# A change to a kernel

A Trainium2 kernel in raw Bass. Each change is traced through the code before it is run; then its result is given, and at the end why.

## The inputs

The reference program's inputs, by name, type and shape:

~~~text
L0_attn_hidden_states: float32 [1, 2048, 128]
L0_attn_w_attn: float32 [128, 384]
L0_attn_b_attn: float32 [384]
L0_attn_w_proj: float32 [128, 128]
L0_attn_b_proj: float32 [128]
L0_ffn_w_gate: float32 [352, 128]
L0_ffn_w_up: float32 [352, 128]
L0_ffn_w_down: float32 [128, 352]
~~~

## The kernel

This version passes the check below. Parts that the changes do not touch are left out, as marked.

~~~python
from contextlib import ExitStack
import concourse.bass as bass
from concourse import mybir
F32 = mybir.dt.float32
BF16 = mybir.dt.bfloat16
I32 = mybir.dt.int32
ALU = mybir.AluOpType
ACT = mybir.ActivationFunctionType
AX_X = mybir.AxisListType.X
P = 128
S, D = 2048, 128
NT = S // P
NH = 16
HD = D // NH
SCALE = float(HD) ** -0.5
GQ = 512
NG = S // GQ
TPG = GQ // P
NQ = NH // 4
PARTS = 3
ROWS = PARTS * PARTS * HD
ROWS_PAD = 96
MROW = ROWS_PAD
K_MAX, K_ST = ROWS_PAD, P
F = 352
BLK = 16
FCH = [(0, 128), (128, 128), (256, 96)]
XW = S + 6 * P + F
SC_COLS = 35
W_PIECES = [4, 5, 6]
X_PIECES = [0, 1, 2, 3]
PIECES = {n: (S + 3 * P * k, (3 * P, 3 * P, F)[k]) for k, n in enumerate(W_PIECES)}
PIECES.update({n: (S - GQ * (k + 1), GQ) for k, n in enumerate(X_PIECES)})
VC = HD + 1
SLOTS = 8
BANKS = 7
OUT_BANK = 7
WARM = 20
NEG = -1e30
EPS = 1e-5
BELOW_TIE = 1.0 - 3 * 2.0 ** -23
EXPONENT = 0x7F800000
ROUND = 1.5 * 2.0 ** 22
CHUNKS = [3, 2, 1, 0]
GROUPS = [3, 2, 0, 1]
TILES = [TPG * g + a for g in GROUPS for a in range(TPG)]
FIRST_LEAD = 74
SOON, SOON_MORE = 32, 24
FFN_AT, FFN_GAP = 150, 118
CHUNK_AT = [0, 0, 2, 60]
FP4_RANK = 6.5
DIST_RANK, V_RANK, SEL_RANK, SCALE_RANK = 8, 8, 4.3, 4.5
HELD_RANK, HELD_FREE = 5.5, 3
SILU_STAGES, FP4_STAGES = 9, 6
MAX_AHEAD, EXP_AHEAD, VEC_AHEAD = 3, 2, 3
POOL_QUEUE, LAST_QUEUE = 3800, 1500
MROWS = 3
FILL = 200
WEIGHTS_AT = 62000
SEEN = 60
PV_SWITCH = 310
ROWS_COPY, ROWS_ISSUE = 560, 620
PE_COL, PE_DRAIN = 1 / 2.4, 165
ACT_COL, ACT_START, ACT_DRAIN = 0.834, 50, 120
VEC_COL, VEC_START, VEC_DRAIN = 1.042, 64, 88
POOL_COL, POOL_START = 2.04, 220
DMA_ROWS, DMA_LATE_ROWS, DMA_HEADS, DMA_CHUNK, DMA_NEXT = 6000, 4500, 8000, 20000, 13000
ROWS_BY_ACT, OUT_SLACK = 5, 3000
def plan():
    units = [(g, hq) for g in GROUPS for hq in range(NQ)]
    steps = [(u, b) for u, (g, _) in enumerate(units) for b in reversed(range(TPG * g, NT))]
    blocks = [min(b - TPG * units[u][0] + 1, TPG) for u, b in steps]
    first_step = {u: min(s for s, (v, _) in enumerate(steps) if v == u) for u in range(len(units))}
    last_step = {u: max(s for s, (v, _) in enumerate(steps) if v == u) for u in range(len(units))}
    unit_work = [4 * sum(blocks[first_step[u]:last_step[u] + 1]) for u in range(len(units))]
    total = sum(unit_work)
    queues = {e: {} for e in ("PE", "ACT", "DVE", "POOL")}
    def add(engine, item, took, drain, needs, at=0, rank=2):
        queues[engine].setdefault(item[0], []).append((item, took, drain, needs, at, rank))
    def pe(item, columns, needs, **more):
        add("PE", item, columns * PE_COL + 15, PE_DRAIN, needs, **more)
    def act(item, columns, needs, n=1, **more):
        add("ACT", item, n * (ACT_START + ACT_COL * columns), ACT_DRAIN, needs, **more)
    def vec(item, columns, needs, **more):
        add("DVE", item, VEC_START + VEC_COL * columns, VEC_DRAIN, needs, **more)
    def pool(item, took, needs, **more):
        add("POOL", item, took, 0, needs, **more)
    add("DVE", ("inv",), 2150, 100, [], rank=0)
    add("DVE", ("kfill", 0), 1750, 100, [], rank=0)
    add("ACT", ("qzero", 0), 2700, 200, [("ACT", ("sqrt", 0))], rank=0)
    pool(("consts",), 11500, [], rank=0)
    for ci in range(NG):
        at = CHUNK_AT[ci]
        first = [("ACT", ("sel", 1, 3))]
        add("DVE", ("stats", ci), 1450, 100, [("DMA", ("x", ci))] + ([("DVE", ("rest", 1, 1))] if ci else []), rank=1)
        if ci in (0, NG - 1):
            add("ACT", ("sqrt", ci), 200, 100, [("DVE", ("stats", ci))], rank=0)
        if ci < 2:
            add("DVE", ("scale", ci), (2800, 800)[ci], 100, [("ACT", ("sqrt", NG - 1 if ci else 0))], rank=1)
        if ci:
            pool(("scale", ci), 2600, [("DVE", ("scale", 1))], rank=2)
        pe(("xnT", ci), 8 * P, [("POOL" if ci else "DVE", ("scale", ci))], rank=1)
        act(("xnT", ci), GQ, [("PE", ("xnT", ci))], rank=1)
        for t in range(2):
            pe(("qk", ci, t), 4 * GQ, [("ACT", ("xnT", ci))], at=at, rank=1)
            act(("qf", ci, t), GQ * 1.2, [("PE", ("qk", ci, t))] + ([("DMA", ("parts", ci - 1, t))] + first if ci else []),
                n=2 if ci else 1, rank=1)
            if ci == 0:
                vec(("rest", t, 0), GQ, [("ACT", ("qf", ci, t))], rank=0)
                vec(("rest", t, 1), GQ, [("ACT", ("p2", ci, t))], rank=0)
            else:
                pool(("split", 2 * ci + t, 0), 1300, [("ACT", ("qf", ci, t))], rank=0)
                pool(("split", 2 * ci + t, 1), 1300, [("ACT", ("p2", ci, t))], rank=0)
            act(("p2", ci, t), GQ, [("DVE", ("rest", t, 0)) if ci == 0 else ("POOL", ("split", 2 * ci + t, 0))], rank=1)
        pe(("v", ci), 4 * GQ, [("ACT", ("xnT", ci))] + first, at=at, rank=V_RANK)
        act(("v", ci), P, [("PE", ("v", ci))], n=4, rank=3)
        if ci:
            for part in range(4):
                if ci == 1:
                    add("ACT", ("qzero", 1, part), 920, 200, first, at=at, rank=4)
# ... lines 121 to 132 left out
    for n in range(len(PIECES)):
        for k in range(FP4_STAGES):
            needs = [("DVE", ("fp4", n, k - 1))] if k else [
                ("PE", ("xnT", X_PIECES.index(n))) if n in X_PIECES else ("DMA", ("weights",))]
            needs += [("DVE", ("rest", 1, 1))] if n == k == 0 else []
            needs += [("POOL", ("fp4", n - 1, 1))] if k == 5 and n else []
# ... lines 139 to 143 left out
    for m in range(3):
        pe(("wT", m), 6 * P, [("POOL", ("fp4", W_PIECES[-1], 2))], rank=3)
        act(("wT", m), F, [("PE", ("wT", m))], rank=2)
    for k in range(NG):
        pe(("xqT", k), 8 * P, [("POOL", ("fp4", X_PIECES[k], 2)), ("PE", ("v", k)), ("PE", ("qk", k, 1))], rank=3)
        act(("xqT", k), GQ, [("PE", ("xqT", k))], rank=2)
    for u, (g, hq) in enumerate(units):
        for a, j in sorted(((a, j) for a in range(TPG) for j in range(4)), key=lambda o: o[1] if u == 0 else 0):
            if True:
                for c in range(g, NG):
                    n = GQ - P * a if c == g else GQ
                    item = ("max", u, a, j, c)
                    h = 4 * hq + j
                    if g == GROUPS[0]:
                        needs = [("DVE", ("sel", 0, h)), ("ACT", ("sel", 1, h))] if hq == 0 else [
                            ("DMA", ("heads", 0 if hq == 1 else 1))]
# ... lines 160 to 175 left out
    for e in range(4 * len(steps)):
# ... lines 177 to 179 left out
        needs = [("DMA", ("rows", u))]
        if units[u][0] == GROUPS[0]:
            needs += [("ACT", ("dist", NG - 1))] if e == 0 else []
        pe(("st", e), n + (P if b < TPG * units[u][0] + TPG else 0), needs, rank=6)
        act(("st", e), n, [("PE", ("st", e))], rank=5)
    for s, (u, b) in enumerate(steps):
        needs = [("any", ("weigh", 4 * s + j)) for j in range(4)] + [("ACT", ("v", CHUNKS.index(b // TPG)))]
        if s == first_step[u] and u:
# ... lines 188 to 204 left out
        at = FFN_AT + FFN_GAP * i
# ... lines 206 to 224 left out
    def lead_at(work):
        for (x0, y0), (x1, y1) in zip(corners, corners[1:]):
            if work <= x1:
                return y0 + (y1 - y0) * (work - x0) / (x1 - x0)
        return total
    orders = {e: [] for e in queues}
    clock = {e: 800.0 for e in queues}
    seen = {("DMA", ("x", ci)): 4750 + 700 * ci for ci in range(NG)}
    seen[("DMA", ("hankel",))] = 25000
    seen[("DMA", ("weights",))] = WEIGHTS_AT
    pair_vec, weighed_by = {}, {}
    late = []
# ... lines 237 to 259 left out
    def free_banks(now):
        return [b for b in range(BANKS) if holder[b] is None or (released(holder[b]) or 1e12) <= now]
    def ready(engine, head, now):
        item, _, _, needs, at, _ = head
        if work["st"] < at:
            return None
        last = 0.0
        for e, o in needs:
            when = seen.get((weighed_by.get(o[1]) if e == "any" else e, o))
            if when is None:
                return None
            last = max(last, when)
        return last
# ... lines 273 to 299 left out
    def take(engine, head, now):
# ... lines 301 to 345 left out
        seen[(engine, item)] = end
# ... lines 347 to 355 left out
        if kind == "split" and item[2] == 1:
            ci, t = item[1] // 2, item[1] % 2
            seen[("DMA", ("parts", ci, t))] = end + 4000
            if t:
# ... lines 360 to 362 left out
                for gi in range(1, NG):
                    if GROUPS[gi] == CHUNKS[ci] and gi == 1:
                        seen[("DMA", ("q", gi))] = end + DMA_CHUNK
        if engine == "PE" and kind == "st" and item[1] % 4 == 3:
# ... lines 367 to 383 left out
        engine = min(busy, key=lambda e: clock[e])
# ... lines 385 to 415 left out
def build(nc, x, w_attn, b_attn, w_proj, b_proj, w_gate, w_up, w_down, out):
    units, steps, orders, pair_vec, bank_of, prior = plan()
    max_no = {o: n for n, o in enumerate(o for o in orders["PE"] if o[0] == "max")}
    sel_no = {o: n for n, o in enumerate(o for o in orders["PE"] if o[0] == "sel")}
    step_no = {s: n for n, s in enumerate(steps)}
    last_max = {u: max(n for o, n in max_no.items() if o[1] == u) for u in range(len(units))}
    def before(o, kind):
        return sum(1 for p in orders["DVE"][:orders["DVE"].index(o)] if p[0] == kind)
    def weighed(n, vec):
        return sum(1 for v in pair_vec[:n] if v == vec)
    def heads_weighed(n):
        return sum(1 for e in range(n) if pair_vec[e // 2])
    def parts_of(u):
        g, hq = units[u]
        return g, hq, len(range(g, NG))
    with ExitStack() as ctx:
        def sb(name, shape, dt):
            return ctx.enter_context(nc.sbuf_tensor(name, shape, dt))
        def sem(name):
            return ctx.enter_context(nc.semaphore(name))
        psum = ctx.enter_context(nc.psum_tensor("psum", [P, 8, 512], F32))
        xin = sb("xin", [P, NT, D], F32)
        xw = sb("xw", [P, XW], F32)
        ring = sb("ring", [P, SLOTS, 2, GQ], F32)
        ring_flat = ring[:].rearrange("p a b c -> p (a b c)")
        kop = sb("kop", [P, NH, S], BF16)
        qop = sb("qop", [P, 2, NH, GQ], BF16)
        fbuf = xw[:, 0:4 * F].rearrange("p (k f) -> p k f", k=4)
        dist = sb("dist", [P, S], F32)
        invd = sb("invd", [P, S // P + 1], F32)
        vaug = sb("vaug", [P, NT, VC * NH + 32 - VC], F32)
        xnT = sb("xnT", [P, S], F32)
        xqT = xnT
        att = xw[:, S:S + GQ].rearrange("p (t d) -> p t d", d=D)
        attT = xw[:, S + GQ:S + 2 * GQ]
        rz = sb("rz", [P, TPG, 4], F32)
        osb = sb("osb", [P, 2, GQ], F32)
        hT = sb("hT", [P, 2, 3, P], F32)
        qx = hT[:].rearrange("p a m n -> p (a m n)")
        wa = sb("wa", [P, 3 * D], F32)
        wp = sb("wp", [P, D], F32)
        wgT = sb("wgT", [P, F], F32)
        wuT = sb("wuT", [P, F], F32)
        wdT = sb("wdT", [P, 3, D], F32)
        bqk = sb("bqk", [P, 2], F32)
        bv = sb("bv", [P, 1], F32)
        krow = sb("krow", [P, 1], F32)
        krow2 = sb("krow2", [P, 1], F32)
# ... lines 464 to 484 left out
        inv_dram = nc.dram_tensor("inv_dram", [P * (S // P + 1)], F32, kind="Internal").ap()
        parts_dram = nc.dram_tensor("parts_dram", [2, NG, PARTS, HD, NH, GQ], BF16, kind="Internal").ap()
        x_loaded = [sem(f"x_loaded{c}") for c in range(NG)]
        wa_loaded = sem("wa_loaded")
        w_loaded = sem("w_loaded")
        zeroed = sem("zeroed")
        hankel_loaded = sem("hankel_loaded")
        dist_psum = sem("dist_psum")
# ... lines 493 to 514 left out
        krow_seq = sem("krow_seq")
        krow_ready = sem("krow_ready")
# ... lines 517 to 527 left out
        scales_zeroed = sem("scales_zeroed")
        late_loaded = sem("late_loaded")
        heads_loaded = [sem(f"heads_loaded{i}") for i in range(2)]
        next_loaded = sem("next_loaded")
        bn_seq = sem("bn_seq")
        parts_stored = [sem(f"parts_stored{n}") for n in range(2 * NG)]
        vones_ready = sem("vones_ready")
        kop_loaded = [sem(f"kop_loaded{c}") for c in range(NG)]
        qop_loaded = [sem(f"qop_loaded{c}") for c in range(NG)]
# ... lines 537 to 578 left out
        def head(e):
            u, b = steps[e // 4]
            d = b - TPG * units[u][0]
            return u, b, d, P * min(d + 1, TPG)
        def bank(*o):
            return psum[:, bank_of[o], :]
        def gate_of(i):
            return bank("gate", i)[:, 0:F]
        def famax_of(i):
            return bank("gate", i)[:, F:F + F // BLK]
        def down_of(i):
            return bank("gate", i)[:, 0:D]
        x_t = x[0].rearrange("(t p) d -> p t d", p=P)
        out_t = out[0].rearrange("(t p) d -> p t d", p=P)
        N_W = 6
        first_keys = slice(GQ * CHUNKS[0], GQ * (CHUNKS[0] + 1))
        def rest(t):
            return qc[t][:]
        def load_k(sp, c, h0, h1, signal):
            for i in range(PARTS):
                r = PARTS * HD * i
                sp.dma_start(kop[r:r + PARTS * HD, h0:h1, GQ * c:GQ * (c + 1)],
                             parts_dram[1, c, :, :, h0:h1].rearrange("j d h n -> (j d) h n")).then_inc(signal, 16)
        def load_q(sp, gi, h0, h1, signal):
            for i in range(PARTS):
                r = PARTS * HD * i
                part_i = parts_dram[0, GROUPS[gi], i:i + 1, :, h0:h1].rearrange("i d h n -> i d (h n)")
                sp.dma_start(qop[r:r + PARTS * HD, gi % 2, h0:h1, :].rearrange("p h n -> p (h n)"),
                             part_i.to_broadcast([PARTS, HD, (h1 - h0) * GQ])).then_inc(signal, 16)
        def load_rows(queue, u):
            hq = parts_of(u)[1]
            for i in range(PARTS):
                queue.dma_start(qop[MROW + i:MROW + i + 1, u // NQ % 2, 4 * hq:4 * hq + 4, :],
                                mrow[4 * i:4 * i + 4, u % MROWS, :]).then_inc(mrow_loaded[u % MROWS], 16)
        def slot(p):
            return ring[:, p % SLOTS]
        def weights(d, n):
            return dist[:, S - P - P * d:S - P - P * d + n]
        def bank_free_for(engine, *o):
            if prior[o] is None:
                return
            kind, which = prior[o][0:2]
            if kind == "max":
                engine.wait_ge(max_used, max_no[prior[o]] + 1)
            elif kind == "st" and pair_vec[which // 2]:
                engine.wait_ge(weighed_vec, heads_weighed(which + 1))
            elif kind == "st":
                engine.wait_ge(exp_done, which + 1)
            elif kind == "c4":
                engine.wait_ge(round_ready, which + 1)
            elif kind == "sel":
                engine.wait_ge((sel_q_ready, sel_k_ready)[which], prior[o][2] + 1)
            elif kind == "xnT":
                engine.wait_ge(xnT_ready, which + 1)
            elif kind == "qk" and which == 0:
                engine.wait_ge(part3_vec, prior[o][2] + 1)
            elif kind == "qk":
                engine.wait_ge(copy_ready, 2 * which + prior[o][2] - 1)
            elif kind == "v":
                engine.wait_ge(v_ready, which + 1)
            elif kind == "dist":
                engine.wait_ge(dist_ready, which + 1)
            elif kind == "rows":
                engine.wait_ge(mT_ready, which + 1)
            elif kind == "close":
                engine.wait_ge(att_ready, which + 1)
            elif kind == "turn":
                engine.wait_ge(attT_ready, which + 1)
            elif kind == "wT":
                engine.wait_ge(wT_ready, which + 1)
            elif kind == "xqT":
                engine.wait_ge(xqT_ready, which + 1)
            elif kind == "up":
                engine.wait_ge(up_copied, which + 1)
            elif kind == "gate":
                engine.wait_ge(down_used, which + 1)
            elif kind == "project":
                engine.wait_ge(fin_ready, which + 1)
            else:
                raise ValueError(kind)
        @block.sync
        def _(sp):
            for c in CHUNKS:
                sp.dma_start(xin[:, TPG * c:TPG * (c + 1), :], x_t[:, TPG * c:TPG * (c + 1), :]
                             ).then_inc(x_loaded[c], 16)
            sp.wait_ge(inv_ready, 1)
            sp.dma_start(inv_dram.rearrange("(p n) -> p n", p=P), invd[:]).then_inc(inv_stored, 16)
            sp.wait_ge(inv_stored, 16)
            sp.dma_start(hankel, bass.AP(inv_dram.tensor, 0, [[1, P], [1, S]])).then_inc(hankel_loaded, 16)
            for ci, c in enumerate(CHUNKS):
                h0 = 4 if ci == 0 else 0
                for i in range(PARTS):
                    for t in range(2):
                        n = 2 * ci + t
                        if i < 2:
                            sp.wait_ge((part1_ready, part2_ready)[i], n + 1)
                        elif ci == 0:
                            sp.wait_ge(part3_vec, t + 1)
                        else:
                            sp.wait_ge(part3_pool, n - 1)
                        sp.dma_start(parts_dram[t, c, i, :, h0:].rearrange("d h n -> h d n"),
                                     qpart[HD * h0:, t, i]).then_inc(parts_stored[n], 16)
                sp.wait_ge(parts_stored[2 * ci], 16 * PARTS)
                sp.wait_ge(parts_stored[2 * ci + 1], 16 * PARTS)
                if ci == 0:
                    sp.wait_ge(k_filled_vec, 1)
                    sp.wait_ge(q_zeroed, 1)
                    for part, (h0, h1) in enumerate(((4, 8), (8, NH))):
                        load_q(sp, 0, h0, h1, heads_loaded[part])
                        load_k(sp, c, h0, h1, heads_loaded[part])
                else:
                    sp.wait_ge(k_filled_act, 4 * ci)
                    if c == GROUPS[1]:
                        sp.wait_ge(q_zeroed, 5)
                        load_q(sp, 1, 0, 4, next_loaded)
                        load_k(sp, c, 0, 4, next_loaded)
                        load_q(sp, 1, 4, NH, qop_loaded[c])
                        load_k(sp, c, 4, NH, kop_loaded[c])
                    else:
                        load_k(sp, c, 0, NH, kop_loaded[c])
                    if c == GROUPS[1]:
                        sp.wait_ge(zeroed, 1)
                        for m, w in enumerate((w_gate, w_up)):
                            o = S + 3 * P * m
                            sp.dma_start(xw[:, o:o + 2 * P].rearrange("p (t k) -> p t k", t=2),
                                         w[0:2 * P, :].rearrange("(t p) k -> p t k", p=P)).then_inc(w_loaded, 16)
                            sp.dma_start(xw[0:F - 2 * P, o + 2 * P:o + 3 * P], w[2 * P:F, :]).then_inc(w_loaded, 16)
                        sp.dma_start(xw[:, S + 6 * P:XW], w_down).then_inc(w_loaded, 16)
                        sp.dma_start(wp[:], w_proj).then_inc(w_loaded, 16)
                        sp.dma_start(bv[:], b_attn[2 * D:3 * D].rearrange("(p o) -> p o", o=1)).then_inc(late_loaded, 16)
                        sp.dma_start(wdT[F - 2 * P:F - 2 * P + 1, 2], b_proj.rearrange("(a n) -> a n", a=1)).then_inc(late_loaded, 16)
            for o in orders["SP"]:
                if o[0] == "q":
                    gi = o[1]
                    last = (NQ * (gi - 2) + NQ - 1, TPG * GROUPS[gi - 2])
                    sp.wait_ge(st_psum, 4 * step_no[last] + 4)
                    load_q(sp, gi, 0, NH, qop_loaded[GROUPS[gi]])
                if o[0] == "rows":
                    sp.wait_ge(mT_ready, o[1] + 1)
                    load_rows(sp, o[1])
                if o[0] == "out":
                    gi, g = o[1], GROUPS[o[1]]
                    sp.wait_ge(fin_ready, gi + 1)
                    sp.wait_ge(down_used, TPG * (gi + 1))
                    sp.dma_start(out_t[:, TPG * g:TPG * (g + 1), :],
                                 xin[:, TPG * g:TPG * (g + 1), :]).then_inc(stored, 16)
            sp.wait_ge(stored, 16 * NG)
        @block.gpsimd
        def _(pool):
            g_ = nc.gpsimd
            g_.iota(invd[:].bitcast(I32), pattern=[[-1, S // P + 1]], base=S,
                    channel_multiplier=-(S // P + 1)).then_inc(iota_ready, 1)
            g_.memset(krow[:], 1.0).then_inc(krow_seq, 1)
            g_.memset(krow2[:], 1.0019378662109375).then_inc(krow_seq, 1)
            g_.memset(sel.rearrange("p t i j r -> p (t i j r)").bitcast(F32), 0.0).then_inc(pool_seq, 1)
            for n, k in enumerate((krow2, krow)):
                pool.wait_ge(krow_seq, 2 + n)
                g_.affine_select(out=k[:], in_=k[:], compare_op=ALU.is_ge, fill=0.0, base=-MROW,
                                 pattern=[[0, 1]], channel_multiplier=1).then_inc(krow_seq, 1)
                pool.wait_ge(krow_seq, 3 + n)
                g_.affine_select(out=k[:], in_=k[:], compare_op=ALU.is_ge, fill=0.0, base=MROW + PARTS - 1,
                                 pattern=[[0, 1]], channel_multiplier=-1).then_inc(krow_ready, 1)
            g_.memset(identf[:], 0.0).then_inc(pool_seq, 1)
            g_.memset(identb[:], 0.0).then_inc(pool_seq, 1)
            pool.wait_ge(pool_seq, 3)
            for m in (identf, identb):
                g_.affine_select(out=m[:], in_=m[:], compare_op=ALU.not_equal, fill=1.0, base=0,
                                 pattern=[[-1, P]], channel_multiplier=1).then_inc(consts_ready, 1)
            pool.wait_ge(consts_ready, 2)
            for i in range(PARTS):
                for j in range(4):
                    d8 = identb[:, HD * j:HD * (j + 1)].rearrange("p (o d) -> p o d", o=1).to_broadcast([P, PARTS, HD])
                    of_q = sel[:, 0, i, j, 24 * i:24 * i + 24].rearrange("p (k d) -> p k d", d=HD)
                    of_k = sel[:, 1, i, j, 0:72].rearrange("p (k e) -> p k e", e=24)[:, :, HD * i:HD * (i + 1)]
                    g_.tensor_copy(of_q, d8).then_inc(sel_ready, 1)
                    g_.tensor_copy(of_k, d8).then_inc(sel_ready, 1)
            g_.memset(tri_q[:], 0.0).then_inc(pool_seq, 1)
            g_.memset(tri_k[:], 0.0).then_inc(pool_seq, 1)
            g_.memset(flip[:], 0.0).then_inc(pool_seq, 1)
            g_.memset(mxp[:].rearrange("p a b c -> p (a b c)"), NEG).then_inc(pool_seq, 1)
            pool.wait_ge(pool_seq, 7)
            g_.affine_select(out=flip[:], in_=flip[:], compare_op=ALU.not_equal, fill=1.0, base=1 - P,
                             pattern=[[1, P]], channel_multiplier=1).then_inc(consts_ready, 1)
            g_.affine_select(out=tri_q[:], in_=tri_q[:], compare_op=ALU.is_ge, fill=NEG, base=0,
                             pattern=[[1, P]], channel_multiplier=-1).then_inc(consts_ready, 1)
            g_.affine_select(out=tri_k[:], in_=tri_k[:], compare_op=ALU.is_ge, fill=NEG, base=0,
                             pattern=[[-1, P]], channel_multiplier=1).then_inc(consts_ready, 1)
            heads = vaug[:, :, 0:VC * NH].rearrange("p t (h e) -> p t h e", e=VC)
            g_.memset(heads[:, :, :, HD:VC], 1.0).then_inc(vones_ready, 1)
            g_.memset(vaug[:, :, VC * NH:], 1.0).then_inc(vones_ready, 1)
            g_.memset(xw[:, S:S + 6 * P], 0.0).then_inc(zeroed, 1)
            for o in orders["POOL"]:
                if o[0] == "split":
                    _, n, k = o
                    t = n % 2
                    if k == 0:
                        pool.wait_ge(part1_ready, n + 1)
                        pool.wait_ge(copy_ready, n - 1)
                        g_.tensor_tensor(rest(t), rest(t), qpart[:, t, 0], ALU.subtract).then_inc(rest1_pool, 1)
                    else:
                        pool.wait_ge(part2_ready, n + 1)
                        g_.tensor_tensor(qpart[:, t, 2], rest(t), qpart[:, t, 1], ALU.subtract).then_inc(part3_pool, 1)
                if o[0] == "scale":
                    ci = o[1]
                    tiles = slice(TPG * CHUNKS[ci], TPG * (CHUNKS[ci] + 1))
                    xn = xw[:, 0:S].rearrange("p (t d) -> p t d", d=D)[:, tiles]
                    pool.wait_ge(rstd_ready, 1)
                    g_.tensor_tensor(xn, xin[:, tiles], moments[:, tiles, 0:1].to_broadcast([P, TPG, D]),
                                     ALU.subtract).then_inc(centred, 1)
                    pool.wait_ge(centred, ci)
                    g_.tensor_tensor(xn, xn, st1[:, 0, tiles].rearrange("p (t o) -> p t o", o=1).to_broadcast(
                        [P, TPG, D]), ALU.mult).then_inc(xn_pool, 1)
                if o[0] == "fp4":
                    _, n, k = o
                    x0, w = PIECES[n]
                    v, c = xw[:, x0:x0 + w], qx[:, 0:w]
                    if k == 0:
                        pool.wait_ge(round_ready, n + 1)
                        g_.tensor_tensor(v, v, c, ALU.add).then_inc(fp4_seq, 1)
                    if k == 1:
                        pool.wait_ge(fp4_seq, 2 * n + 1)
                        g_.tensor_tensor(v, v, c, ALU.subtract).then_inc(fp4_seq, 1)
                    if k == 2:
                        pool.wait_ge(fp4_seq, 2 * n + 2)
                        blocks = v.rearrange("p (a b) -> p a b", b=BLK)
                        g_.tensor_tensor(blocks, blocks, sc[:, n, 0:w // BLK].rearrange(
                            "p (a o) -> p a o", o=1).to_broadcast([P, w // BLK, BLK]), ALU.mult).then_inc(xwq_ready, 1)
                        if n == len(PIECES) - 1:
                            pool.wait_ge(xwq_ready, n + 1)
                            g_.memset(hT[F - 2 * P:F - 2 * P + 1, :, 2], 1.0).then_inc(hones_ready, 1)
                            pool.wait_ge(hones_ready, 1)
                if o[0] == "weigh":
                    p = o[1] // 2
                    _, _, d, n = head(o[1])
                    if weighed(p, False) == 0:
                        pool.wait_ge(dist_ready, NG)
                    pool.wait_ge(exp_done, 2 * p + 2)
                    both = weights(d, n).rearrange("p (o n) -> p o n", o=1).to_broadcast([P, 2, n])
                    g_.tensor_tensor(slot(p)[:, :, 0:n], slot(p)[:, :, 0:n], both, ALU.mult).then_inc(weighed_pool, 1)
                if o[0] == "minor":
                    u = o[1]
                    s = u % 2
                    pool.wait_ge(mneg_ready, 2 * u + 2)
                    g_.tensor_tensor(mres[:, s], mneg[:, s], mpart[:, s, :, 0], ALU.subtract).then_inc(parts_seq, 1)
                    pool.wait_ge(parts_seq, 2 * u + 1)
                    g_.tensor_copy(mpart[:, s, :, 1], mres[:, s]).then_inc(parts_seq, 1)
                    pool.wait_ge(parts_seq, 2 * u + 2)
                    g_.tensor_tensor(mpart[:, s, :, 2], mres[:, s], mpart[:, s, :, 1],
                                     ALU.subtract).then_inc(mparts_ready, 1)
                if o[0] == "quant":
                    i = o[1]
                    v, c = fbuf[:, 2], fbuf[:, 1]
# ... lines 831 to 839 left out
        def _(act):
            a_ = nc.scalar
            act.dma_start(wa[:], w_attn).then_inc(wa_loaded, 16)
            act.dma_start(bqk[:], b_attn[0:2 * D].rearrange("(t p) -> p t", p=P),
                          allow_slow_non_contiguous=True).then_inc(wa_loaded, 16)
            def constant(out, heads, which):
                a, b = krow2[:], out.bitcast(F32)
                source = a.rearrange("p (a b) -> p a b", b=1).to_broadcast([P, heads, GQ // 2])
                return a_.activation(b, source, ACT.Identity, scale=0.0, bias=a if which == "k" else 0.0)
            for o in orders["ACT"]:
# ... lines 850 to 898 left out
                if o[0] == "v":
                    ci, c = o[1], CHUNKS[o[1]]
                    act.wait_ge(v_psum, ci + 1)
                    act.wait_ge(vones_ready, 2)
                    for a in range(TPG):
                        ins = a_.activation(
# ... lines 905 to 911 left out
                if o[0] == "wT":
# ... lines 913 to 916 left out
                    else:
                        for i, (_, k) in enumerate(FCH):
                            ins = a_.activation(wdT[0:k, i], bank(*o)[0:k, P * i:P * (i + 1)], ACT.Identity)
                        ins.then_inc(wT_ready, 1)
                if o[0] == "xqT":
# ... lines 922 to 975 left out
                if o[0] == "turn":
                    g = o[1]
                    act.wait_ge(attT_psum, g + 1)
                    if g == 0:
                        act.wait_ge(late_loaded, 16 * 2)
                    else:
                        act.wait_ge(proj_psum, g)
                    a_.activation(attT, bank(*o), ACT.Identity, bias=bv[:]).then_inc(attT_ready, 1)
                if o[0] == "evac":
                    u = o[1]
                    act.wait_ge(pv_done, step_no[(u, TPG * units[u][0])] + 1)
                    if u >= 2:
                        act.wait_ge(att_ready, u - 1)
                    a_.activation(osb[:, u % 2], psum[:, OUT_BANK, :], ACT.Identity).then_inc(o_ready, 1)
        @block.vector
        def _(vec):
            v_ = nc.vector
            count = [0]
            def seq(ins):
                count[0] += 1
                ins.then_inc(vec_seq, 1)
                vec.wait_ge(vec_seq, count[0])
            def spread(ap, n, k):
                return ap.rearrange("p (a o) -> p a o", o=1).to_broadcast([P, n, k])
            xn = xw[:, 0:S].rearrange("p (t d) -> p t d", d=D)
            def tiles_of(ci):
                return range(TPG * CHUNKS[ci], TPG * CHUNKS[ci] + TPG)
            def row_stats(ci):
                tiles = tiles_of(ci)
                vec.wait_ge(x_loaded[CHUNKS[ci]], 16)
                for t in tiles:
                    v_.bn_stats(stats[:, t % TPG], xin[:, t]).then_inc(bn_seq, 1)
                for a, t in enumerate(tiles):
                    vec.wait_ge(bn_seq, 8 * ci + a + 1)
                    v_.bn_aggr(moments[:, t], stats[:, t % TPG]).then_inc(bn_seq, 1)
                vec.wait_ge(bn_seq, 8 * ci + 8)
                v_.tensor_scalar(st1[:, 2, tiles[0]:tiles[0] + TPG], moments[:, tiles[0]:tiles[0] + TPG, 1],
                                 0.25, 0.25 * EPS, ALU.mult, ALU.add).then_inc(var_ready, 1)
            def row_scale(ci):
                tiles = slice(TPG * CHUNKS[0], NT) if ci == 0 else slice(0, TPG * CHUNKS[0])
                vec.wait_ge(std_ready, ci + 1)
                seq(v_.reciprocal(st1[:, 4, tiles], st1[:, 3, tiles]))
                seq(v_.tensor_tensor(st1[:, 4, tiles], st1[:, 4, tiles], st1[:, 2, tiles], ALU.mult))
                seq(v_.tensor_tensor(st1[:, 5, tiles], st1[:, 4, tiles], st1[:, 3, tiles], ALU.add))
                if ci:
                    v_.reciprocal(st1[:, 0, tiles], st1[:, 5, tiles]).then_inc(rstd_ready, 1)
                    return
                seq(v_.reciprocal(st1[:, 0, tiles], st1[:, 5, tiles]))
                for t in tiles_of(ci):
                    ins = v_.tensor_scalar(xn[:, t], xin[:, t], moments[:, t, 0:1], st1[:, 0, t:t + 1],
                                           ALU.subtract, ALU.mult)
                ins.then_inc(xn_ready, 1)
            v_.memset(amax[:].rearrange("p n k -> p (n k)"), 0.0).then_inc(scales_zeroed, 1)
            def inverse_list():
                vec.wait_ge(iota_ready, 1)
                seq(v_.tensor_copy(invd[:], invd[:].bitcast(I32)))
                seq(v_.tensor_scalar(invd[:], invd[:], 1.0, None, ALU.max))
                v_.reciprocal(invd[:], invd[:]).then_inc(inv_ready, 1)
            def fp4_scale(n, k):
                x0, w = PIECES[n]
                v, c, nb = xw[:, x0:x0 + w], qx[:, 0:w], w // BLK
                blocks = v.rearrange("p (a b) -> p a b", b=BLK)
                if k == 0:
                    vec.wait_ge(scales_zeroed, 1)
                    if n in W_PIECES:
                        vec.wait_ge(w_loaded, 16 * N_W)
                    else:
                        vec.wait_ge(xnT_psum, X_PIECES.index(n) + 1)
                    ins = v_.tensor_reduce(amax[:, n, 0:nb], blocks, AX_X, ALU.max, apply_absolute_value=True)
                else:
                    vec.wait_ge(fp4_scaled, (FP4_STAGES - 1) * n + k)
                if k == 1:
                    ins = v_.tensor_scalar(sc[:, n].rearrange("p (a b) -> p a b", b=7), amax[:, n],
                                           1.0 / 6.0, 1e-12, ALU.mult, ALU.max)
                if k == 2:
                    bank_free_for(vec, "c4", n)
                    ins = v_.reciprocal(bank("c4", n)[:, 0:nb], sc[:, n, 0:nb])
                if k == 3:
                    ins = v_.scalar_tensor_tensor(out=blocks, in0=blocks, scalar=BELOW_TIE,
                                                  in1=spread(bank("c4", n)[:, 0:nb], nb, BLK), op0=ALU.mult, op1=ALU.mult)
                if k == 4:
                    ins = v_.tensor_scalar(bank("c4", n)[:, 0:w].bitcast(I32), v.bitcast(I32), EXPONENT, None,
                                           ALU.bitwise_and)
                if k < FP4_STAGES - 1:
                    ins.then_inc(fp4_scaled, 1)
                else:
                    if n:
                        vec.wait_ge(fp4_seq, 2 * n)
                    v_.tensor_scalar(c, bank("c4", n)[:, 0:w], 1.0, ROUND, ALU.max, ALU.mult).then_inc(round_ready, 1)
            for o in orders["DVE"]:
                if o[0] == "inv":
                    inverse_list()
                if o[0] == "kfill":
                    vec.wait_ge(krow_ready, 1)
                    v_.tensor_copy(kop[:, 4:, first_keys].bitcast(F32), krow2[:].rearrange(
                        "p (a b) -> p a b", b=1).to_broadcast([P, NH - 4, GQ // 2])).then_inc(k_filled_vec, 1)
                if o[0] == "stats":
                    row_stats(o[1])
                if o[0] == "scale":
                    row_scale(o[1])
                if o[0] == "rest":
                    _, t, k = o
                    if k == 0:
                        vec.wait_ge(part1_ready, t + 1)
                        v_.scalar_tensor_tensor(out=bank("qk", 0, t), in0=bank("qk", 0, t), scalar=bqk[:, t:t + 1],
                                                in1=qpart[:, t, 0], op0=ALU.add,
                                                op1=ALU.subtract).then_inc(rest1_vec, 1)
                    else:
                        vec.wait_ge(part2_ready, t + 1)
                        v_.tensor_tensor(qpart[:, t, 2], bank("qk", 0, t), qpart[:, t, 1],
                                         ALU.subtract).then_inc(part3_vec, 1)
                if o[0] == "sel":
                    vec.wait_ge(sel_psum, sel_no[o] + 1)
                    v_.tensor_copy(qop[:, 0, o[2], :], bank(*o)).then_inc(sel_q_ready, 1)
                if o[0] == "fp4":
                    fp4_scale(o[1], o[2])
                if o[0] == "silu":
                    _, i, k = o
                    gate, famax = gate_of(i), famax_of(i)
                    up, v, h = (fbuf[:, m] for m in range(1, 4))
                    c = up
                    fb = F // BLK
                    hb = h.rearrange("p (a b) -> p a b", b=BLK)
                    if k == 0:
                        vec.wait_ge(curve_ready, 2 * i + 2)
                        vec.wait_ge(up_copied, i + 1)
                        ins = v_.scalar_tensor_tensor(out=gate, in0=v, scalar=1.0, in1=gate,
                                                      op0=ALU.add, op1=ALU.mult)
# ... lines 1104 to 1183 left out
                if o[0] == "add":
                    g = GROUPS[o[1]]
                    res = xin[:, TPG * g:TPG * (g + 1), :]
                    vec.wait_ge(proj_psum, o[1] + 1)
# ... lines 1188 to 1193 left out
        def _(pe):
# ... lines 1195 to 1198 left out
            def bank_free(*o):
                bank_free_for(pe, *o)
            seen_k = [False] * NG
            seen_q = [False] * NG
            for o in orders["PE"]:
                if o[0] == "warm":
                    nc.tensor.transpose(psum[:, OUT_BANK, 0:P], identf[:], identf[:])
                if o[0] == "xnT":
# ... lines 1207 to 1212 left out
                    for t in range(TPG * c, TPG * (c + 1)):
                        ins = nc.tensor.transpose(bank(*o)[:, P * (t % TPG):P * (t % TPG + 1)],
                                                  xw[:, P * t:P * (t + 1)], identf[:])
                    ins.then_inc(xnT_psum, 1)
                if o[0] == "qk":
# ... lines 1218 to 1251 left out
                if o[0] == "wT":
                    pe.wait_ge(xwq_ready, W_PIECES[-1] + 1)
                    for m, (f0, k) in enumerate(FCH):
                        if i < 2:
                            c0 = S + 3 * P * i + P * m
                            ins = nc.tensor.transpose(bank(*o)[:, f0:f0 + k], xw[0:k, c0:c0 + P], identf[0:k, 0:k])
                        else:
                            c0 = S + 6 * P + f0
                            ins = nc.tensor.transpose(bank(*o)[0:k, P * m:P * (m + 1)], xw[:, c0:c0 + k], identf[:])
                    ins.then_inc(wT_psum, 1)
                if o[0] == "xqT":
                    pe.wait_ge(xwq_ready, X_PIECES[i] + 1)
                    for t in range(TPG * CHUNKS[i], TPG * (CHUNKS[i] + 1)):
                        ins = nc.tensor.transpose(bank(*o)[:, P * (t % TPG):P * (t % TPG + 1)],
                                                  xw[:, P * t:P * (t + 1)], identf[:])
                    ins.then_inc(xqT_psum, 1)
                if o[0] == "gu":
# ... lines 1269 to 1278 left out
                if o[0] == "hT":
                    i = o[1]
                    pe.wait_ge(hq_ready, i + 1)
                    for m, (f0, k) in enumerate(FCH):
                        ins = nc.tensor.transpose(bank("gate", i)[0:k, P * m:P * (m + 1)], fbuf[:, 2, f0:f0 + k],
                                                  identf[:])
                    ins.then_inc(hT_psum, 1)
                if o[0] == "down":
                    i = o[1]
                    pe.wait_ge(hT_ready, i + 1)
                    if i == 0:
                        pe.wait_ge(late_loaded, 16 * 2)
                        pe.wait_ge(hones_ready, 1)
                    for m, (_, k) in enumerate(FCH):
                        k += m == 2
                        ins = mm(down_of(i), hT[0:k, i % 2, m], wdT[0:k, m], start=(m == 0), stop=(m == 2))
                    ins.then_inc(down_psum, 1)
                if o[0] == "max":
# ... lines 1297 to 1309 left out
                    if u > NQ and not seen_q[g]:
                        seen_q[g] = True
                        pe.wait_ge(qop_loaded[g], 16 * 3)
                    if u > NQ and c != GROUPS[0] and not seen_k[c]:
                        seen_k[c] = True
                        pe.wait_ge(kop_loaded[c], 16 * 3)
# ... lines 1316 to 1378 left out
                if o[0] == "project":
# ... lines 1380 to 1382 left out
                    for a in range(TPG):
                        ins = mm(bank(*o)[:, P * a:P * (a + 1)], attT[:, P * a:P * (a + 1)], wp[:],
                                 start=True, stop=True)
                    ins.then_inc(proj_psum, 1)
_INS = ['L0_attn_hidden_states', 'L0_attn_w_attn', 'L0_attn_b_attn', 'L0_attn_w_proj', 'L0_attn_b_proj',
        'L0_ffn_w_gate', 'L0_ffn_w_up', 'L0_ffn_w_down']
_OUTS = [((1, S, D), 'float32')]
def kernel(**inputs):
# ... lines 1391 to 1396 left out
    for name in _INS:
        a = _np.ascontiguousarray(inputs[name])
        arrays[f"in_{name}_dram"] = a
        args.append(nc.dram_tensor(f"in_{name}_dram", a.shape, _mybir.dt.from_np(a.dtype), kind="ExternalInput").ap())
    for i, (shape, dtype) in enumerate(_OUTS):
        dt = _mybir.dt.from_np(_np.dtype(dtype))
        args.append(nc.dram_tensor(f"out_{i}_dram", shape, dt, kind="ExternalOutput").ap())
# ... lines 1404 to 1408 left out
~~~

## The check

Each version is built for the chip and then run in the instruction-level simulator with its race detector on. The run must end, and the outputs must be finite and agree with the reference within bounds. A version can fail by a data race, a semaphore race, a deadlock, NaN or inf, wrong values, a read of memory that it has not written, or a refusal by the build. The simulator fills memory that was never written with NaN and refuses most reads of bytes that still belong to an earlier tile.

## Change 1, to the kernel above

~~~diff
--- before.py
+++ after.py
@@ -27,8 +27,8 @@
 FCH = [(0, 128), (128, 128), (256, 96)]
 XW = S + 6 * P + F
 SC_COLS = 35
-W_PIECES = [4, 5, 6]
-X_PIECES = [0, 1, 2, 3]
+W_PIECES = [0, 1, 2]
+X_PIECES = [3, 4, 5, 6]
 PIECES = {n: (S + 3 * P * k, (3 * P, 3 * P, F)[k]) for k, n in enumerate(W_PIECES)}
 PIECES.update({n: (S - GQ * (k + 1), GQ) for k, n in enumerate(X_PIECES)})
 VC = HD + 1
@@ -56,7 +56,7 @@
 POOL_QUEUE, LAST_QUEUE = 3800, 1500
 MROWS = 3
 FILL = 200
-WEIGHTS_AT = 62000
+WEIGHTS_AT = 9500
 SEEN = 60
 PV_SWITCH = 310
 ROWS_COPY, ROWS_ISSUE = 560, 620
@@ -663,6 +663,15 @@
                              ).then_inc(x_loaded[c], 16)
             sp.wait_ge(inv_ready, 1)
             sp.dma_start(inv_dram.rearrange("(p n) -> p n", p=P), invd[:]).then_inc(inv_stored, 16)
+            for m, w in enumerate((w_gate, w_up)):
+                o = S + 3 * P * m
+                sp.dma_start(xw[:, o:o + 2 * P].rearrange("p (t k) -> p t k", t=2),
+                             w[0:2 * P, :].rearrange("(t p) k -> p t k", p=P)).then_inc(w_loaded, 16)
+                sp.dma_start(xw[0:F - 2 * P, o + 2 * P:o + 3 * P], w[2 * P:F, :]).then_inc(w_loaded, 16)
+            sp.dma_start(xw[:, S + 6 * P:XW], w_down).then_inc(w_loaded, 16)
+            sp.dma_start(wp[:], w_proj).then_inc(w_loaded, 16)
+            sp.dma_start(bv[:], b_attn[2 * D:3 * D].rearrange("(p o) -> p o", o=1)).then_inc(late_loaded, 16)
+            sp.dma_start(wdT[F - 2 * P:F - 2 * P + 1, 2], b_proj.rearrange("(a n) -> a n", a=1)).then_inc(late_loaded, 16)
             sp.wait_ge(inv_stored, 16)
             sp.dma_start(hankel, bass.AP(inv_dram.tensor, 0, [[1, P], [1, S]])).then_inc(hankel_loaded, 16)
             for ci, c in enumerate(CHUNKS):
@@ -696,17 +705,6 @@
                         load_k(sp, c, 4, NH, kop_loaded[c])
                     else:
                         load_k(sp, c, 0, NH, kop_loaded[c])
-                    if c == GROUPS[1]:
-                        sp.wait_ge(zeroed, 1)
-                        for m, w in enumerate((w_gate, w_up)):
-                            o = S + 3 * P * m
-                            sp.dma_start(xw[:, o:o + 2 * P].rearrange("p (t k) -> p t k", t=2),
-                                         w[0:2 * P, :].rearrange("(t p) k -> p t k", p=P)).then_inc(w_loaded, 16)
-                            sp.dma_start(xw[0:F - 2 * P, o + 2 * P:o + 3 * P], w[2 * P:F, :]).then_inc(w_loaded, 16)
-                        sp.dma_start(xw[:, S + 6 * P:XW], w_down).then_inc(w_loaded, 16)
-                        sp.dma_start(wp[:], w_proj).then_inc(w_loaded, 16)
-                        sp.dma_start(bv[:], b_attn[2 * D:3 * D].rearrange("(p o) -> p o", o=1)).then_inc(late_loaded, 16)
-                        sp.dma_start(wdT[F - 2 * P:F - 2 * P + 1, 2], b_proj.rearrange("(a n) -> a n", a=1)).then_inc(late_loaded, 16)
             for o in orders["SP"]:
                 if o[0] == "q":
                     gi = o[1]
@@ -766,7 +764,10 @@
             heads = vaug[:, :, 0:VC * NH].rearrange("p t (h e) -> p t h e", e=VC)
             g_.memset(heads[:, :, :, HD:VC], 1.0).then_inc(vones_ready, 1)
             g_.memset(vaug[:, :, VC * NH:], 1.0).then_inc(vones_ready, 1)
-            g_.memset(xw[:, S:S + 6 * P], 0.0).then_inc(zeroed, 1)
+            pool.wait_ge(vones_ready, 2)
+            third = xw[F - 2 * P:P, S:S + 6 * P].rearrange("p (m t k) -> p m t k", m=2, t=3)[:, :, 2]
+            g_.memset(third, 0.0).then_inc(zeroed, 1)
+            pool.wait_ge(zeroed, 1)
             for o in orders["POOL"]:
                 if o[0] == "split":
                     _, n, k = o
@@ -1039,6 +1040,7 @@
                     vec.wait_ge(scales_zeroed, 1)
                     if n in W_PIECES:
                         vec.wait_ge(w_loaded, 16 * N_W)
+                        vec.wait_ge(zeroed, 1)
                     else:
                         vec.wait_ge(xnT_psum, X_PIECES.index(n) + 1)
                     ins = v_.tensor_reduce(amax[:, n, 0:nb], blocks, AX_X, ALU.max, apply_absolute_value=True)
~~~

### Trace

1. The diff, hunk by hunk.
 - `W_PIECES`/`X_PIECES`: weights become pieces 0–2, x chunks 3–6. This renumbers `PIECES`, the `amax`/`sc` rows, and the `fp4_scaled`, `fp4_seq`, `round_ready`, `xwq_ready` thresholds.
 - `WEIGHTS_AT`: 62000 to 9500, a planner estimate.
 - SP: eight weight DMAs (`xw[:, S:]`, `wp`, `bv`, one row of `wdT`) move in front of `sp.wait_ge(inv_stored, 16)`.
 - SP: the old block goes, and `sp.wait_ge(zeroed, 1)` with it.
 - Pool: the memset of `xw[:, S:S + 6 * P]` shrinks to `third`, between waits on `vones_ready` and `zeroed`.
 - DVE: weight pieces also wait `zeroed`.

2. Piece geometry. W: k=0 gives (2048, 384), k=1 (2432, 384), k=2 (2816, 352), ending at 3168 = `XW`. X: n=3 gives (1536, 512), n=4 (1024, 512), n=6 (0, 512). Chunk `CHUNKS[0]`=3 holds columns 1536–2047, so `X_PIECES.index(n)` still names the right chunk. Seven rows in all, as before.

3. Does the removed `zeroed` wait leave the DMA racing the memset? `F - 2 * P` = 96, so `third` lies on partitions 96–127. Within columns 2048–2815 the view is (m=2, t=3, k=128) and `[:, :, 2]` picks 2304–2431 and 2688–2815. The gate/up DMAs write all partitions of t=0,1 (2048–2303, 2432–2687) and `xw[0:F - 2 * P, o + 2 * P:o + 3 * P]`, partitions 0–95. The sets are disjoint, and together they cover pieces 0 and 1 completely. `w_down` fills 2816–3167. No byte has two unordered writers here.

4. Is the memset legal? SBUF, fp32, shape [32, 2, 128], partition start 96, dim 0 stepping one row; the later dims stay inside the partition. The memset of `heads` above already has more dims. Nothing in it breaks the access-pattern rule.

5. Who reads pieces 0–2 first? DVE stage k=0: `vec.wait_ge(w_loaded, 16 * N_W)` and `vec.wait_ge(zeroed, 1)`. Increments on `w_loaded`: two per matrix, times two, plus `w_down` and `wp`, six DMAs, 96 = 16·6. The Trainium skill warns that DMAs sharing a semaphore can fill an intermediate threshold; here the threshold is the full total, so all must have landed. `late_loaded` likewise gets 32 against `16 * 2`. Unwritten reads are excluded.

6. Could the early wait deadlock? Weight DMAs are issued after `sp.wait_ge(inv_ready, 1)`. DVE's `inv` has no needs and rank 0, while fp4 (0,0) needs `("DVE", ("rest", 1, 1))`; that item needs x, qk and ACT work, so `inv` should be ordered first. `iota_ready` comes from Pool's first instruction. `zeroed` comes from Pool's preamble, whose waits (`krow_seq`, `pool_seq`, `consts_ready`, `vones_ready`) are all on Pool's own increments. SP waits on neither `zeroed` nor fp4 before issuing. No cycle is visible.

7. Added Pool waits: `vones_ready` gets two increments from the two preceding memsets, and `zeroed` one. Each reaches its value. ACT's `vones_ready` wait of 2 is unaffected.

8. fp4 counters. The planner appends n=0..6, k=0..5 into one queue per kind, so n ascends. DVE at n=0, k=1 waits `fp4_scaled` 1; n=3, k=1 waits 16, and 15 increments from three pieces plus one reach it; n=6, k=5 waits 35 = 5·7. Pool n=0, k=1 waits `fp4_seq` 1; n=3, k=2 waits 8; n=6, k=2 waits 14. DVE k=5 waits `fp4_seq` 2n, so `qx` is not overwritten until Pool's previous subtract is finished.

9. Consumers. `wT` waits `xwq_ready` 3, reachable only when all three weight pieces are done. `xqT` waits 4, 5, 6, 7. In-place rewriting of x columns starts after `xnT_psum` index+1, so PE's first transposes have read them.

10. `qx` aliases `hT`. The memset of `hT[96:97, :, 2]` belongs to `n == len(PIECES) - 1` = 6, still the last piece whichever kind it is, after `xwq_ready` 7. `hones_ready` still has its one increment, and `down` waits for it.

11. Is an ordering lost because weights no longer come last? Formerly `wT` implied that every x piece was quantised. `fbuf` covers xw columns 0–1407, shared with chunks 2, 1, 0, and FFN scratch also ends in `hT`. If FFN 0 could start after `wT` and the first `xqT` only, it might overwrite x columns still unread. The `gu` waits and planner needs are left out. What is printed: FFN is held to `at = FFN_AT + FFN_GAP * i`, 150 work units in, while fp4 now starts at about 10 µs instead of keeping its last three pieces until 62 µs. `xqT` has rank 3 on PE and needs its piece ready, and the `v` and `qk` items of its chunk before it. PE starts matmuls in program order, so an `xqT` ahead of `gu` has read its columns before ACT or DVE can act on `gu`'s result. That leaves a residual risk with no printed line showing a failure.

12. Early targets. `wp`, `bv` have their own `sb` allocations. Row 96 of `wdT[..., 2]` is disjoint from ACT's `wdT[0:k, i]` with k=96. Columns 2048–2815 were formerly cleared by Pool at the same early point, so they held nothing live then. Apart from `attT` (columns 2560–3071), any alias of columns 2816–3167 would be in the omitted allocations; no other is printed. `att` and `attT` overwrite xw from S on much later, while the `wT` reads now come earlier, which widens that gap.

13. PSUM banks. A c4 item may now follow or precede other kinds. `bank_free_for` handles `qk` 0 (`part3_vec`), `sel`, `xnT`, `v` and `c4` (`round_ready`, which+1), with n ascending so thresholds mean what they meant. The planner's `take` and `released` are left out.

14. Weighing. No fault follows from a printed line. The riskiest new access is the unguarded early weight DMA beside the Pool memset; the partition split at 96 closes it, with both waits before DVE's reduce. The open remainder is the FFN/`xqT` order in step 11. A pass is forecast.

Verdict before the run: it passes the check (chance of passing: 80 in 100).

### Result

The version passed the check.

## Why change 1 passed

A near version failed with a data race:

~~~text
RaceCondition: Serialization hazard (Pool instruction with Q7 core 6 writing SBUF partitions 96-111 then Pool instruction with Q7 core 0 writing SBUF partitions 96-111): the earlier instruction is Pool instruction #13 and engine Pool is only synchronized with Pool instructions through #12 when the current instruction issues; two Q7 cores both reading, or both writing, the same 16 SBUF partitions at the same time can corrupt data and hang the Pool engine (seen on trn2 hardware). Make the Pool engine wait for the earlier instruction's completion before it issues the current one.
Earlier instruction:
[cut]
~~~

From that version to this one:

~~~diff
--- before.py
+++ after.py
@@ -737,6 +737,4 @@
                 g_.affine_select(out=k[:], in_=k[:], compare_op=ALU.is_ge, fill=0.0, base=MROW + PARTS - 1,
                                  pattern=[[0, 1]], channel_multiplier=-1).then_inc(krow_ready, 1)
-            for m in range(2):
-                g_.memset(xw[F - 2 * P:P, S + 3 * P * m + 2 * P:S + 3 * P * (m + 1)], 0.0).then_inc(zeroed, 1)
             g_.memset(identf[:], 0.0).then_inc(pool_seq, 1)
             g_.memset(identb[:], 0.0).then_inc(pool_seq, 1)
@@ -767,4 +765,8 @@
             g_.memset(heads[:, :, :, HD:VC], 1.0).then_inc(vones_ready, 1)
             g_.memset(vaug[:, :, VC * NH:], 1.0).then_inc(vones_ready, 1)
+            pool.wait_ge(vones_ready, 2)
+            third = xw[F - 2 * P:P, S:S + 6 * P].rearrange("p (m t k) -> p m t k", m=2, t=3)[:, :, 2]
+            g_.memset(third, 0.0).then_inc(zeroed, 1)
+            pool.wait_ge(zeroed, 1)
             for o in orders["POOL"]:
                 if o[0] == "split":
@@ -1039,5 +1041,5 @@
                     if n in W_PIECES:
                         vec.wait_ge(w_loaded, 16 * N_W)
-                        vec.wait_ge(zeroed, 2)
+                        vec.wait_ge(zeroed, 1)
                     else:
                         vec.wait_ge(xnT_psum, X_PIECES.index(n) + 1)
~~~

The weakest place is the Pool memset of `third = xw[F - 2 * P:P, ...]`, which starts at partition 96. In a Pool compute instruction the Q7 cores are counted from the operand's start partition, so core 0 writes partitions 96–111 here, while in a neighbour starting at partition 0 core 6 does. The message gives the rule: two cores both writing, or both reading, the same 16 partitions must be separated by a Pool wait. The Trainium skill adds, in its GPSIMD engine reference, that consecutive Pool instructions are no barrier between cores.

`pool.wait_ge(vones_ready, 2)` holds the memset until both preceding `vaug` memsets, which start at partition 0, are complete. `pool.wait_ge(zeroed, 1)` holds whatever follows in `orders["POOL"]`.

The near version had neither wait. Its two memsets came directly after the `affine_select` that increments `krow_ready`, a [P, 1] operand from partition 0. That `affine_select` and the first memset are likely the pair: the message has core 6, then core 0, on 96–111. The following `identf` memset was equally unguarded (not run past the first error).

The old kernel needed no such waits around this memset, because `xw[:, S:S + 6 * P]` starts at partition 0.

On a chip. No chip run of this version is shown, and a pass in the simulator leaves that open.

The trace in hindsight. No step reached the Pool core hazard. Step 4 noted "partition start 96" and tested only legality. Step 7 named both deciding waits but checked only that their counts are reached. Step 14 named the "unguarded early weight DMA" as riskiest; the risk the near run exposes is the memset's start partition.

Step 11's "fp4 now starts at about 10 µs" is false: `("fp4", 0, 0)` also needs `("DVE", ("rest", 1, 1))`. The plan's 4750 + 1450 + 2800, then about 442, 477 and 868 for `xnT` and the first `qk`, already give 10787 before `qf`.

The pass settles, for the simulator, the FFN doubt of step 11 and the bank doubt of step 13; both rested on left-out lines.

To carry over. When a Pool compute operand is changed to start at a nonzero partition, recount the Q7 cores from that start. Check that a Pool wait or an explicit drain separates it from the Pool instructions before and after that write (where it writes) or read (where it reads) the same 16 partitions with another core.
